# A change to a kernel

A Trainium2 kernel in raw Bass. Each change is traced through the code before it is run; then its result is given, and at the end why.

## The inputs

The reference program's inputs, by name, type and shape:

~~~text
x: float32 [4, 256, 256]
ctx_512: float32 [4, 256, 64]
g_xattn: float32 [2]
g_ffn: float32 [2]
L0_xattn_W_k: float32 [64, 64]
L0_xattn_b_k: float32 [64]
L0_xattn_ln_gamma: float32 [256]
L0_xattn_ln_beta: float32 [256]
L0_ffn_router_w: float32 [8, 256]
L0_ffn_gate_w: float32 [8, 688, 256]
L0_ffn_up_w: float32 [8, 688, 256]
L0_ffn_down_w: float32 [8, 256, 688]
L1_xattn_W: float32 [1, 128]
L1_xattn_b: float32 [1]
L1_ffn_gate_w: float32 [15, 256]
L1_ffn_w1: float32 [15, 176, 256]
L1_ffn_w2: float32 [15, 256, 176]
L1_ffn_w3: float32 [15, 176, 256]
L1_ffn_sw1: float32 [176, 256]
L1_ffn_sw2: float32 [256, 176]
L1_ffn_sw3: float32 [176, 256]
~~~

## The kernel

This version passes the check below. Parts that the changes do not touch are left out, as marked.

~~~python
import concourse.bass as bass
from concourse import mybir
from contextlib import ExitStack
P = 128
B, N, H, D = 4, 256, 256, 64
T = B * N
NT = T // P
NS = NT // 2
AT_ONCE = 4
KH = H // P
HALF = P // 2
E0, F0 = 8, 688
E1, F1 = 15, 176
# ... lines 14 to 52 left out
LN_EPS = 1e-5
# ... lines 54 to 56 left out
UNITS = 4096.0
def build(nc, x, xt, small, vecs, router, const_f, const_h, gu0, wd0, gu1, wd1, out):
# ... lines 59 to 72 left out
    with ctx:
        def sb(name, shape, dt=fp32):
            return ctx.enter_context(nc.sbuf_tensor(name, shape, dt))
        def sem(name):
            return ctx.enter_context(nc.semaphore(name))
# ... lines 78 to 80 left out
        xn, edge, xs = (rows3[:, n * NT * H:(n + 1) * NT * H].rearrange("p (i h) -> p i h", h=H) for n in range(3))
        stage_dn0 = rows3[:, NT * H - WD0:NT * H]
        stage_gu0 = rows3[:, NT * H:NT * H + GU0]
        small_sb = sb("small_sb", [M_ROWS, M_ALL])
        vec_sb = sb("vec_sb", [P, V_ALL])
        router_sb = sb("router_sb", [P, KH, E0 + E1])
        cf = sb("cf", [P, C_ALL])
        ch = sb("ch", [P, H_ALL], fp16)
        neg_mean = sb("neg_mean", [P, B])
        key_sum = sb("key_sum", [P, B])
        floor = sb("floor", [P, NT])
# ... lines 92 to 98 stand in the diff
        values = lower[:, 0:T].rearrange("p (i d) -> p i d", d=P)
        kv = sb("kv", [P, NT, D])
        hh1 = kv[:].rearrange("p i d -> p (i d)")[:, 0:2 * NF1 * FC1].rearrange("p (r f) -> p r f", r=2)
        half_si = sb("half_si", [P, NT])
        half_b = sb("half_b", [P, NT])
        pT = sb("pT", [P, 2, H])
        oT = lower[:, T:2 * T].rearrange("p (i n) -> p i n", n=P)
        z = sb("z", [P, 4, N])
        st = sb("st", [P, NT, 6])
        mv = sb("mv", [P, NT, 2])
        ve = sb("ve", [P, NT])
        rs = sb("rs", [P, NT])
        mx = sb("mx", [P, NT])
        nmx = sb("nmx", [P, NT])
        sm = sb("sm", [P, NT])
        rc = sb("rc", [P, NT])
        cc = sb("cc", [P, NT])
# ... lines 116 to 126 left out
        th_early = hh[:, 0:NS * F1].rearrange("p (i f) -> p i f", f=F1)
# ... lines 128 to 134 left out
        psum = [ctx.enter_context(nc.psum_tensor(f"bank{i}", [P, 512], fp32)) for i in range(8)]
        ident = cf[:, C_ID:C_ID + P]
        x_here = [sem(f"x_here{i}") for i in range(B)]
        xt_here = [sem(f"xt_here{i}") for i in range(B)]
# ... lines 139 to 155 left out
        x2_var, x2_rstd = sem("x2_var"), sem("x2_rstd")
        mix_ready, mixed = sem("mix_ready"), sem("mixed")
        half_shared, gu_copied, z_copied, z_added, late_added = (
            sem("half_shared"), sem("gu_copied"), sem("z_copied"), sem("z_added"), sem("late_added"))
        sj_done, si_done, si_copied, edge_th, edge_c_ready, edge_ready = (
            sem("sj_done"), sem("si_done"), sem("si_copied"), sem("edge_th"), sem("edge_c_ready"), sem("edge_ready"))
# ... lines 162 to 187 left out
        class Mixture:
            def __init__(m, n, experts, tiles, chunks, wide, ahead):
                m.n, m.E, m.S, m.ahead = n, experts, tiles, ahead
                m.chunks, m.wide = chunks, wide
                m.logits = [psum[bank][:, 0:2 * experts].rearrange("p (i e) -> p i e", e=experts)
# ... lines 193 to 199 stand in the diff
                m.shifted, m.exps = sem(f"shifted{n}"), sem(f"exps{n}")
                m.ranks_done = sem(f"ranks_done{n}")
                m.onehots_ready, m.inverse_done = sem(f"onehots_ready{n}"), sem(f"inverse_done{n}")
# ... lines 203 to 207 left out
                m.gu_done, m.th_done, m.h_made = sem(f"gu_done{n}"), sem(f"th_done{n}"), sem(f"h_made{n}")
                m.hT_done = sem(f"hT_done{n}")
                m.hT_copied_a, m.hT_copied_v = sem(f"hT_copied_a{n}"), sem(f"hT_copied_v{n}")
                m.y_done, m.y_copied = sem(f"y_done{n}"), sem(f"y_copied{n}")
                m.y_stored = [sem(f"y_stored{n}{r}") for r in range(RING if n else 0)]
                m.y_here = [sem(f"y_here{n}{b}") for b in range(B)]
# ... lines 214 to 234 left out
        last_tile = work("ends", E0, dt=i32)
        rest, parts = work("rest", 2 * NT), work("parts", 3, 2 * NT, dt=fp16)
# ... lines 237 to 242 stand in the diff
                step(s, s % RING)
        def weights_of(eng, expert, t):
# ... lines 245 to 250 left out
        def since(eng, semaphore, value):
            if value > 0:
                eng.wait_ge(semaphore, value)
# ... lines 254 to 256 left out
        def _(sp):
            for b in range(B):
                sp.dma_start(xT_all[:, b].rearrange("p k n -> p (k n)"), xt_t[:, b]).then_inc(xt_here[b], 16)
                sp.dma_start(xs[:, 2 * b:2 * b + 2, :], x_t[:, 2 * b:2 * b + 2, :]).then_inc(x_here[b], 16)
# ... lines 261 to 270 left out
            for b in range(B):
                sp.wait_ge(x1_made, 2 * b + 2)
                sp.dma_start(sums_t[:, 2 * b:2 * b + 2, :], xs[:, 2 * b:2 * b + 2, :]).then_inc(base_stored, 16)
                sp.wait_ge(mix[0].xn_ready, 2 * b + 2)
                sp.dma_start(rows_t[:, 2 * b:2 * b + 2, :], xn[:, 2 * b:2 * b + 2, :]).then_inc(mix[0].rows_stored, 16)
            sp.dma_start(sums_t[:, NT, :], xs[:, NT - 1, :]).then_inc(base_stored, 16)
# ... lines 277 to 283 left out
            for m in mix:
                if m is mix[1]:
                    for b in range(B):
                        sp.wait_ge(m.xn_ready, 2 * b + 2)
                        sp.dma_start(rows_t[:, 2 * b:2 * b + 2, :],
                                     xn[:, 2 * b:2 * b + 2, :]).then_inc(m.rows_stored, 16)
# ... lines 290 to 303 left out
                if m is mix[0]:
                    sp.wait_ge(y_added, 16 * S0)
                    for b in range(B):
                        sp.dma_start(xs[:, 2 * b:2 * b + 2, :], sums_t[:, 2 * b:2 * b + 2, :]).then_inc(m.y_here[b], 16)
# ... lines 308 to 314 left out
            for i in range(NT):
                sp.wait_ge(mix[1].x_new, i + 1)
                sp.dma_start(out_t[:, i, :], xs[:, i, :]).then_inc(out_stored, 16)
            sp.wait_ge(out_stored, 16 * NT)
        @block.gpsimd
        def _(pool):
            minus_half = cf[:, C_NH:C_NH + 1].to_broadcast([P, 2])
            pool.wait_ge(const_here, 16)
            def rstd(b, var, ready, power=rs):
                pool.wait_ge(var, b + 1)
                nc.gpsimd.tensor_tensor(power[:, 2 * b:2 * b + 2], ve[:, 2 * b:2 * b + 2], minus_half,
                                        ALU.pow).then_inc(ready, 1)
# ... lines 327 to 335 left out
            def scatter(m, s):
                if m.n == 0:
                    since(pool, y_added, 16 * s)
                    nc.gpsimd.indirect_dma_start(
                        out=sums, out_offset=bass.IndirectOffsetOnAxis(ap=m.dst[:, s:s + 1], axis=0),
                        in_=y_sb[:, s % RING, :], in_offset=None, compute_op=ALU.add).then_inc(y_added, 16)
# ... lines 342 to 345 left out
            def ready_to_gather(m):
                pool.wait_ge(m.tokens_ready, 1)
                pool.wait_ge(m.rows_stored, 16 * B)
            def exchange(m, begun):
                lead = m.ahead + 1 + RING
                for t in range(begun, lead):
                    since(pool, m.xT_done, t - RING + 1)
                    gather(m, t)
                pool.wait_ge(m.targets_ready, 1)
                if m.n == 0:
                    pool.wait_ge(base_stored, 16 * (B + 1))
                for s in range(m.S):
                    if s + lead < m.S:
                        pool.wait_ge(m.xT_done, s + lead - RING + 1)
                        gather(m, s + lead)
                    pool.wait_ge(m.y_copied, s + 1)
                    scatter(m, s)
            ready_to_gather(mix[0])
            exchange(mix[0], 0)
            rstd(0, x2_var, x2_rstd)
            rstd(1, x2_var, x2_rstd)
            for b in range(B):
                if b + 2 < B:
                    rstd(b + 2, x2_var, x2_rstd)
                rstd(b, mix[1].var, mix[1].rstd)
            m1 = mix[1]
            ready_to_gather(m1)
            exchange(m1, 0)
        @block.scalar
        def _(act):
            act.dma_start(small_sb[:], small).then_inc(small_here, 16)
            act.dma_start(cf[:], const_f).then_inc(const_here, 16)
            act.dma_start(vec_sb[:], vecs.to_broadcast([P, V_ALL])).then_inc(vec_here, 16)
            def copy_kv(h):
                act.wait_ge(kv_done, h + 1)
                nc.scalar.activation(values[:, 4 * h:4 * h + 4, :].rearrange("p i d -> p (i d)"),
                                     psum[5 - h][:, :], ACT.Copy).then_inc(kv_copied, 1)
            def centre_keys(b):
                act.wait_ge(means_ready, b // 2 + 1)
                nc.scalar.activation(keys[:, b, 0, :], psum[3 + 3 * (b // 2)][:, b % 2 * N:(b % 2 + 1) * N],
                                     ACT.Identity, bias=neg_mean[:, b:b + 1]).then_inc(keys_ready, 1)
            def copy_oT(b):
                act.wait_ge(oT_done, b + 1)
                nc.scalar.activation(oT[:, 2 * b:2 * b + 2, :].rearrange("d i n -> d (i n)"),
                                     psum[2 + 5 * (b % 2)][:, 0:N], ACT.Copy).then_inc(oT_copied, 1)
            def square(b):
                act.wait_ge(sim_done, 2 * b + 2)
                for i in (2 * b, 2 * b + 1):
                    nc.scalar.activation(psum[SCORES[i % 4]][:, 0:N], psum[SCORES[i % 4]][:, 0:N], ACT.Square,
                                         accum_out=squares[:, i:i + 1]).then_inc(s_squared, 1)
            def exps(b):
                act.wait_ge(z_ready, b + 1)
# ... lines 398 to 408 stand in the diff
                nc.scalar.activation(dst, psum[bank][:, 0:H], ACT.Copy).then_inc(m.xnT_copied, 1)
            def edge_tanh(h):
                act.wait_ge(sj_done, h + 1)
                for i in range(4 * h, 4 * h + 4):
# ... lines 413 to 419 stand in the diff
            centre_keys(0)
            centre_keys(1)
# ... lines 422 to 429 left out
            nc.scalar.activation(tg[:], vec_sb[:, V_GX:V_GX + 4], ACT.Tanh).then_inc(gates_done, 1)
# ... lines 431 to 435 left out
            exps(1)
            copy_xnTs0(0)
# ... lines 438 to 450 stand in the diff
                if m.n == 1:
                    nc.scalar.activation(m.L2.rearrange("p i e -> p (i e)"),
                                         m.L2.rearrange("p i e -> p (i e)"), ACT.Exp).then_inc(m.exps, 1)
            route_exps(mix[0])
            act.wait_ge(si_done, 1)
            nc.scalar.activation(half_si[:], psum[5][:, 0:NT], ACT.Copy, scale=0.5).then_inc(si_copied, 1)
            def tanh_half(m, t, r):
                if m.n == 0:
                    for c in range(2):
                        act.wait_ge(m.gu_done, 2 * t + c + 1)
                        since(act, m.h_made, 2 * (t - 1) + c + 1)
                        nc.scalar.activation(th[:, c * CH0:(c + 1) * CH0], psum[2 * c][:, 0:CH0], ACT.Tanh,
                                             scale=0.5).then_inc(m.th_done, 1)
# ... lines 464 to 476 stand in the diff
                expert = second_owner(mix[0], t)
                weights_of(act, expert, t)
                nc.scalar.activation(stage_dn0[0:FC0, :], wdn[0:FC0, bass.ds(expert * WD0, WD0)],
                                     ACT.Copy).then_inc(mix[0].dn_staged, 1)
            m = mix[0]
            act.wait_ge(m.experts_ready, 1)
            act.wait_ge(base_stored, 16 * (B + 1))
            act.wait_ge(m.rows_stored, 16 * B)
            expert = second_owner(m, 0)
            weights_of(act, expert, 0)
            for k in range(KH):
                col = (k * 4 + 2) * CH0
                nc.scalar.activation(stage_gu0[:, col:col + 2 * CH0], wgu[:, bass.ds(expert * GU0 + col, 2 * CH0)],
                                     ACT.Copy).then_inc(first_staged, 1)
            stage_down0(0)
            tanh_half(m, 0, 0)
            def step0(s, r):
# ... lines 494 to 502 left out
                nc.scalar.activation(y_sb[:, r, :], psum[7][:, 0:H], ACT.Copy,
                                     scale=share[:, s:s + 1]).then_inc(m.y_copied, 1)
                if s < m.S - (2 if ONE_LAST else 1):
                    stage_down0(s + 1)
            steps(step0, m.S)
            edge_tanh(1)
            m1 = mix[1]
            def mix_rows(b):
                act.wait_ge(mix_ready, b + 1)
                for i in (2 * b, 2 * b + 1):
                    nc.scalar.activation(xn[:, i, :], xs[:, i, :], ACT.Identity, bias=nmx[:, i:i + 1],
                                         scale=cc[:, i:i + 1]).then_inc(mixed, 1)
# ... lines 515 to 540 stand in the diff
                                     ACT.Copy).then_inc(m1.dn_staged, 1)
            for n, (_, gu_a, gu_z, dn_a, dn_z) in enumerate(second_weights()):
                act.wait_ge(w1_here[n], 16 * (gu_z > gu_a) + 16 * (dn_z > dn_a))
            for i in range(NS):
                copy_hT(m1, i, i % 2)
                if i >= NS - 2:
                    tanh_half(m1, i + 2, i % 2)
                copy_z(i, i)
                if i == 0:
# ... lines 550 to 555 stand in the diff
                    tanh_half(m1, s + (NS + 2), r % 2)
                if s < m1.S:
                    act.wait_ge(m1.y_done, s + (NS + 1))
                    if s >= RING:
                        act.wait_ge(m1.y_stored[r], s * 4 - 4 * r)
                    nc.scalar.activation(y_sb[:, r, :], psum[7][:, 0:H], ACT.Copy).then_inc(m1.y_copied, 1)
                    if s < m1.S - 2:
                        stage_down1(s + 2)
                else:
                    copy_z(NS + s - m1.S, NS + s)
            steps(step1, LATE)
        @block.vector
        def _(dve):
            count = [0]
            def then(instruction):
                count[0] += 1
                instruction.then_inc(dve_step, 1)
                dve.wait_ge(dve_step, count[0])
            def did(instruction):
                count[0] += 1
                instruction.then_inc(dve_step, 1)
                return count[0]
            def after(n):
                dve.wait_ge(dve_step, n)
            def stats(src, b, eps, scale, signal):
                tiles = (2 * b, 2 * b + 1)
                ends = [did(nc.vector.bn_stats(st[:, i, :], src(i))) for i in tiles]
                for i, end in zip(tiles, ends):
                    after(end)
                    last = did(nc.vector.bn_aggr(mv[:, i, :], st[:, i, :]))
                after(last)
                nc.vector.tensor_scalar(ve[:, 2 * b:2 * b + 2], mv[:, 2 * b:2 * b + 2, 1], scale, eps,
                                        ALU.mult, ALU.add).then_inc(signal, 1)
            def rows_of_x(i):
# ... lines 590 to 602 left out
            def key_means(h):
                dve.wait_ge(kvT_done, h + 1)
                then(nc.vector.tensor_reduce(out=key_sum[:, 2 * h:2 * h + 2], in_=key_bank(h), axis=X, op=ALU.add))
                nc.vector.tensor_scalar(neg_mean[:, 2 * h:2 * h + 2], key_sum[:, 2 * h:2 * h + 2], -1.0 / N, None,
                                        ALU.mult).then_inc(means_ready, 1)
            def gamma_keys(b):
                dve.wait_ge(keys_ready, b + 1)
                nc.vector.tensor_tensor(keys[:, b, 1, :], keys[:, b, 0, :], vec_sb[:, V_GAMMA:V_GAMMA + N],
                                        ALU.mult).then_inc(gamma_keys_ready, 1)
            nc.vector.memset(filler, -1.0 / H).then_inc(ones_ready, 1)
# ... lines 613 to 624 left out
            def centre_router():
                dve.wait_ge(router_mean, 1)
                dve.wait_ge(router_here, 16)
# ... lines 628 to 638 stand in the diff
                nc.vector.scalar_tensor_tensor(out=ve[:, two], in0=squares[:, two], scalar=1.0 / N,
                                               in1=floor[:, two], op0=ALU.mult, op1=ALU.add).then_inc(s_var, 1)
            def score_norm(b):
                tiles = (2 * b, 2 * b + 1)
                dve.wait_ge(s_rstd, b + 1)
                for i in tiles:
                    nc.vector.scalar_tensor_tensor(
                        out=z[:, i % 4, :], in0=psum[SCORES[i % 4]][:, N:2 * N], scalar=fs[:, i:i + 1],
                        in1=vec_sb[:, V_BETA:V_BETA + N], op0=ALU.mult, op1=ALU.add).then_inc(z_made, 1)
# ... lines 648 to 651 left out
                nc.vector.tensor_scalar(nmx[:, 2 * b:2 * b + 2], mx[:, 2 * b:2 * b + 2], -1.0, None,
                                        ALU.mult).then_inc(z_ready, 1)
            def attend(b):
# ... lines 655 to 657 left out
                then(nc.vector.tensor_scalar(cc[:, 2 * b:2 * b + 2], rc[:, 2 * b:2 * b + 2], tg[:, 0:1], None,
                                             ALU.mult))
                for i in (2 * b, 2 * b + 1):
                    nc.vector.scalar_tensor_tensor(
                        out=xs[:, i, :], in0=z[:, i % 4, :], scalar=cc[:, i:i + 1], in1=xs[:, i, :],
                        op0=ALU.mult, op1=ALU.add).then_inc(x1_made, 1)
                dve.wait_ge(x1_made, 2 * b + 2)
                stats(rows_of_x, b, LN_EPS, 1.0, mix[0].var)
            score_var(0)
            score_norm(0)
            score_var(1)
# ... lines 669 to 674 stand in the diff
            for b in range(2, B):
# ... lines 676 to 684 stand in the diff
                lt = cf[:, C_LT:C_LT + E1 * E1].rearrange("p (a b) -> p a b", a=E1)[:, 0:E, 0:E]
                slots = cf[:, C_SLOT:C_SLOT + 2 * S1]
                def wide(v):
                    return v.unsqueeze(2).to_broadcast([P, v.shape[1], E])
                def less_best(b):
                    two = slice(2 * b, 2 * b + 2)
                    nc.vector.tensor_tensor(m.L2[:, two], m.logits[b], wide(m.v1[:, two]), ALU.subtract)
                nc.vector.memset(m.A[:, NT, :], 0.0)
                for b in range(B):
                    dve.wait_ge(m.logits_done, 2 * b + 2)
                    ends = [did(nc.vector.max(m.top[:, 2 * b + j, :], m.logits[b][:, j, :])) for j in range(2)]
                    for j, end in enumerate(ends):
                        after(end)
                        last = did(nc.vector.max_index(m.which[:, 2 * b + j, :], m.top[:, 2 * b + j, :],
                                                       m.logits[b][:, j, :]))
# ... lines 700 to 706 stand in the diff
                        m.oh[:, k], slots[:, 0:E].unsqueeze(1).to_broadcast([P, NT, E]),
                        wide(m.which[:, :, k]), ALU.is_equal))
                after(last)
                nc.vector.tensor_tensor(m.A[:, 0:NT, :], m.oh[:, 0], m.oh[:, 1], ALU.add).then_inc(m.picked, 1)
                if m.n == 0:
                    nc.vector.memset(hh1[:, :, F1:NF1 * FC1], 0.0)
# ... lines 713 to 723 stand in the diff
                then(nc.vector.tensor_tensor(m.lt, lt, m.tl.unsqueeze(1).to_broadcast([P, E, E]), ALU.mult))
                then(nc.vector.tensor_reduce(out=m.base, in_=m.lt, axis=X, op=ALU.add))
                then(nc.vector.scalar_tensor_tensor(
                    out=m.R2, in0=m.base.unsqueeze(1).to_broadcast([P, NT, E]), scalar=float(HALF),
                    in1=m.ranks[:, 0:NT, :], op0=ALU.mult, op1=ALU.add))
                then(nc.vector.tensor_tensor(m.w12, m.oh,
                                             m.R2.unsqueeze(1).to_broadcast([P, 2, NT, E]), ALU.mult))
                with nc.allow_low_precision("the places are whole numbers below 4096"):
                    then(nc.vector.tensor_reduce(out=m.place, in_=m.w12.rearrange("p k i e -> p (k i) e"),
                                                 axis=X, op=ALU.add))
# ... lines 734 to 738 left out
                for i in range(2 * NT):
                    nc.vector.tensor_scalar(lo1[:, i, :], ch[:, H_LO:H_LO + P], m.lo[:, i:i + 1], val32[:, i:i + 1],
                                            ALU.is_equal, ALU.mult).then_inc(m.onehots_ready, 1)
# ... lines 742 to 753 left out
            def targets(m):
                if m.n == 0:
                    then(nc.vector.tensor_scalar(m.pad, m.inverse, 0.0, cf[:, C_JUNK:C_JUNK + 1],
                                                 ALU.is_equal, ALU.mult))
                    nc.vector.tensor_tensor(m.dst, m.tok, m.pad, ALU.add).then_inc(m.targets_ready, 1)
                else:
                    then(nc.vector.scalar_tensor_tensor(out=m.pad, in0=m.inverse, scalar=0.0,
                                                        in1=cf[:, C_PAD:C_PAD + m.S], op0=ALU.is_equal, op1=ALU.mult))
                    nc.vector.scalar_tensor_tensor(out=m.dst, in0=m.inverse, scalar=-1.0, in1=m.pad,
                                                   op0=ALU.add, op1=ALU.add).then_inc(m.targets_ready, 1)
# ... lines 764 to 780 left out
            def split_shares(m):
# ... lines 782 to 786 left out
                dve.wait_ge(m.rows_stored, 16 * B)
                for q in range(3):
                    nc.vector.tensor_tensor(split[:, :, q], hi1[:, :, 0:S0],
                                            parts[:, q].unsqueeze(2).to_broadcast([P, 2 * NT, S0]),
                                            ALU.mult).then_inc(shares_ready, 1)
                then(nc.vector.reciprocal(m.pad, m.pad))
            def sum_shares():
# ... lines 794 to 796 left out
                nc.vector.tensor_tensor(share, share, mix[0].pad, ALU.mult).then_inc(shares_done, 1)
            def copy_hT(m, s, r):
                dve.wait_ge(m.hT_done, s + 1)
                nc.vector.tensor_scalar(hT[0:m.wide, 4 * P:NF0 * P], psum[5][0:m.wide, 0:(NF0 - 4) * P], 0.5 / UNITS, None,
                                        ALU.mult).then_inc(m.hT_copied_v, 1)
            def hidden(m, t, r, half_step, halves=(0, 1)):
                if m.n == 0:
                    for c in halves:
                        cols = slice(c * CH0, (c + 1) * CH0)
                        dve.wait_ge(m.th_done, 2 * t + c + 1)
                        nc.vector.scalar_tensor_tensor(out=hh[:, cols], in0=th[:, cols], scalar=1.0,
                                                       in1=psum[2 * c][:, 0:CH0], op0=ALU.add,
                                                       op1=ALU.mult).then_inc(half_step, 1)
                        dve.wait_ge(half_step, 2 * t + c + 1)
                        nc.vector.tensor_tensor(hh[:, cols], hh[:, cols], psum[2 * c + 1][:, 0:CH0],
                                                ALU.mult).then_inc(m.h_made, 1)
                else:
                    cols = slice(r * F1, (r + 1) * F1)
                    dve.wait_ge(m.th_done, t + 1)
                    since(dve, m.hT_done, t - 1)
                    nc.vector.scalar_tensor_tensor(out=hh1[:, r, 0:F1], in0=th[:, cols], scalar=1.0,
                                                   in1=psum[r][:, 0:F1], op0=ALU.add,
                                                   op1=ALU.mult).then_inc(half_step, 1)
                    dve.wait_ge(half_step, t + (1 - NS))
                    nc.vector.tensor_tensor(hh1[:, r, 0:F1], hh1[:, r, 0:F1], psum[r][:, F1:2 * F1],
                                            ALU.mult).then_inc(m.h_made, 1)
            def copy_xT(m, t, r):
                dve.wait_ge(m.xT_done, t + 1)
                nc.vector.tensor_copy(xT[:, r, :], psum[6][:, 0:H]).then_inc(m.xT_copied, 1)
# ... lines 826 to 839 left out
            dve.wait_ge(base_stored, 16 * (B + 1))
# ... lines 841 to 873 left out
            def combine(m, b):
                dve.wait_ge(m.y_here[b], 16)
                ends = [did(nc.vector.scalar_tensor_tensor(
                    out=xs[:, i, :], in0=y_got[:, i, 0, :], scalar=m.c1[:, i:i + 1], in1=xs[:, i, :],
                    op0=ALU.mult, op1=ALU.add)) for i in (2 * b, 2 * b + 1)]
                for i, end in zip((2 * b, 2 * b + 1), ends):
                    after(end)
                    nc.vector.scalar_tensor_tensor(
                        out=xs[:, i, :], in0=y_got[:, i, 1, :], scalar=m.c2[:, i:i + 1], in1=xs[:, i, :],
                        op0=ALU.mult, op1=ALU.add).then_inc(m.x_new, 1)
            m1 = mix[1]
            def second(b):
                dve.wait_ge(mix[0].y_here[b], 16)
                stats(rows_of_x, b, LN_EPS, 1.0, x2_var)
# ... lines 888 to 909 stand in the diff
            for b in range(B):
                if b + 2 < B:
                    second(b + 2)
# ... lines 913 to 921 stand in the diff
                if i < 2:
                    dve.wait_ge(gu_copied, i + 1)
                since(dve, m1.hT_done, i - 1)
                nc.vector.scalar_tensor_tensor(out=hh1[:, i % 2, 0:F1], in0=th_early[:, i, :], scalar=1.0,
                                               in1=gate_up[:, 0:F1], op0=ALU.add, op1=ALU.mult).then_inc(half_shared, 1)
                dve.wait_ge(half_shared, i + 1)
                nc.vector.tensor_tensor(hh1[:, i % 2, 0:F1], hh1[:, i % 2, 0:F1], gate_up[:, F1:2 * F1],
                                        ALU.mult).then_inc(m1.h_made, 1)
            def add_early(i):
                dve.wait_ge(z_copied, i + 1)
                nc.vector.tensor_tensor(xs[:, i, :], edge[:, i, :], xs[:, i, :], ALU.add).then_inc(z_added, 1)
# ... lines 933 to 938 stand in the diff
            for n, (_, gu_a, gu_z, dn_a, dn_z) in enumerate(second_weights()):
                dve.wait_ge(w1_here[n], 16 * (gu_z > gu_a) + 16 * (dn_z > dn_a))
# ... lines 941 to 947 left out
            dve.wait_ge(m1.h_made, NS)
# ... lines 949 to 964 left out
            def add_late(i):
                dve.wait_ge(z_copied, i + 1)
                nc.vector.tensor_tensor(xs[:, i, :], edge[:, i, :], xs[:, i, :], ALU.add).then_inc(late_added, 1)
            dve.wait_ge(z_added, NS)
# ... lines 969 to 974 left out
            dve.wait_ge(late_added, NT - NS)
# ... lines 976 to 978 left out
        def _(pe):
            mm = nc.tensor.matmul
            def turn(dst, src):
                return nc.tensor.transpose(dst, src, cf[:, C_ID:C_ID + P])
# ... lines 983 to 1004 left out
            def score(b):
# ... lines 1006 to 1008 left out
                for i in (2 * b, 2 * b + 1):
                    since(pe, z_made, i - 3)
                    mm(psum[SCORES[i % 4]][:, :], oT[:, i, :], keys[:, b].rearrange("d q n -> d (q n)"), start=True,
                       stop=True).then_inc(sim_done, 1)
            def turn_x1(i):
                pe.wait_ge(x1_made, i + 1)
                since(pe, mix[0].xnT_copied, i - 1)
# ... lines 1016 to 1027 stand in the diff
                for k in range(KH):
                    last = mm(m.logits[i // 2][:, i % 2, :], src[:, k * P:(k + 1) * P], rw[:, k, :],
                              start=(k == 0), stop=(k == KH - 1))
                last.then_inc(m.logits_done, 1)
            def ranks(m):
                pe.wait_ge(m.picked, 1)
                mm(m.ranks, ch[:, H_TRI:H_TRI + P], m.A, start=True, stop=False)
                for i in range(NT):
                    last = mm(m.ranks[:, i + 1:NT + 1, :], ch[:, H_ONE:H_ONE + P],
                              m.A[:, i:i + 1, :].to_broadcast([P, NT - i, m.E]), start=False, stop=(i == NT - 1))
# ... lines 1038 to 1073 left out
            pe.wait_ge(oT_copied, B)
# ... lines 1075 to 1107 left out
            def down(m, s, first, second):
                pe.wait_ge(m.hT_copied_a, s + 1)
# ... lines 1110 to 1175 left out
            def gate_up_shared(r, src):
                def weights(k):
                    return wgu[:, k * 2 * F1:(k + 1) * 2 * F1]
                gate_up1(r, src, weights, weights)
            def gate_up_slots(t, r):
                at = owner(m1, t) * GU1 + GU1
                pe.wait_ge(m1.xT_copied, t + 1)
                pe.wait_ge(m1.gu_staged, t + 1)
                gate_up1(r, xT[:, r, :], lambda k: wgu[:, bass.ds(at + k * 2 * F1, 2 * F1)],
# ... lines 1185 to 1194 stand in the diff
                pe.wait_ge(w1_here[n], 16 * (gu_z > gu_a) + 16 * (dn_z > dn_a))
            for i in range(NS):
                if i >= 2:
                    pe.wait_ge(gu_copied, i - 1)
                    pe.wait_ge(m1.th_done, i - 1)
# ... lines 1200 to 1217 left out
            def step1(s, r):
# ... lines 1219 to 1225 left out
                if s == 0:
                    pe.wait_ge(z_copied, NS)
# ... lines 1228 to 1233 left out
                else:
                    pe.wait_ge(z_copied, NS + s - m1.S)
# ... lines 1236 to 1299 left out
~~~

## The check

Each version is built for the chip and then run in the instruction-level simulator with its race detector on. The run must end, and the outputs must be finite and agree with the reference within bounds. A version can fail by a data race, a semaphore race, a deadlock, NaN or inf, wrong values, a read of memory that it has not written, or a refusal by the build. The simulator fills memory that was never written with NaN and refuses most reads of bytes that still belong to an earlier tile.

## Change 1, to the kernel above

~~~diff
--- before.py
+++ after.py
@@ -92,7 +92,9 @@
         squares = sb("squares", [P, NT])
         fs = sb("fs", [P, NT])
         tg = sb("tg", [P, 4])
-        edge_c = sb("edge_c", [P, 2])
+        edge_c = sb("edge_c", [P, 3])
+        tanh_sum, edge_shift, edge_mean = (sb(x, [P, NT]) for x in ("tanh_sum", "edge_shift", "edge_mean"))
+        z_scale, z_bias = sb("z_scale", [P, NT]), sb("z_bias", [P, NT])
         lower = sb("lower", [P, 2 * T])
         keys = edge.rearrange("d (b q) n -> d b q n", q=2)
         xT_all = xn.rearrange("p (b k) n -> p b k n", k=KH)
@@ -193,7 +195,6 @@
                             for bank in ((2, 7, 0, 1) if n == 0 else (4, 5, 3, 6))]
                 m.ranks = psum[0 if n == 0 else 2][:, 0:(NT + 1) * experts].rearrange("p (i e) -> p i e", e=experts)
                 m.inverse = psum[3][:, 0:tiles]
-                m.terms = sem(f"terms{n}")
                 m.var, m.rstd, m.xn_ready = sem(f"var{n}"), sem(f"rstd{n}"), sem(f"xn_ready{n}")
                 m.xnT_done, m.xnT_copied = sem(f"xnT_done{n}"), sem(f"xnT_copied{n}")
                 m.logits_done, m.picked = sem(f"logits_done{n}"), sem(f"picked{n}")
@@ -237,6 +238,8 @@
         split = rows3[:].bitcast(fp16)[:, 0:2 * NT * 3 * S0].rearrange(
             "p (i q s) -> p i q s", q=3, s=S0)
         turned = psum[7][:, 0:3 * S0]
+        norms_ready, x4_made, x4_squared, z_terms = (
+            sem("norms_ready"), sem("x4_made"), sem("x4_squared"), sem("z_terms"))
         mix = [Mixture(0, E0, S0, NF0, FC0, 1), Mixture(1, E1, S1, NF1, FC1, 2)]
         def steps(step, total):
             for s in range(total):
@@ -398,11 +401,11 @@
                 for i in (2 * b, 2 * b + 1):
                     nc.scalar.activation(z[:, i % 4, :], z[:, i % 4, :], ACT.Exp, bias=nmx[:, i:i + 1],
                                          accum_out=sm[:, i:i + 1]).then_inc(exp_done, 1)
-            def norm_rows(m, b):
-                act.wait_ge(m.terms, b + 1)
+            def norm_rows(b):
+                act.wait_ge(norms_ready, b + 1)
                 for i in (2 * b, 2 * b + 1):
                     nc.scalar.activation(xn[:, i, :], xs[:, i, :], ACT.Identity, bias=off[:, i:i + 1],
-                                         scale=rs[:, i:i + 1]).then_inc(m.xn_ready, 1)
+                                         scale=rs[:, i:i + 1]).then_inc(mix[0].xn_ready, 1)
             def copy_xnT(m, i, dst):
                 act.wait_ge(m.xnT_done, i + 1)
                 bank = 5 - i % 2 if m.n == 0 else i % 2
@@ -413,7 +416,8 @@
                     if i == 0:
                         act.wait_ge(si_copied, 1)
                     nc.scalar.activation(edge[:, i, :], psum[h][:, (i // 2 % 2) * N:(i // 2 % 2 + 1) * N],
-                                         ACT.Tanh, bias=half_si[:, i:i + 1], scale=0.5).then_inc(edge_th, 1)
+                                         ACT.Tanh, bias=half_si[:, i:i + 1], scale=0.5,
+                                         accum_out=tanh_sum[:, i:i + 1]).then_inc(edge_th, 1)
             def copy_xnTs0(b):
                 for i in (2 * b, 2 * b + 1):
                     copy_xnT(mix[0], i, xT[:, i % 2, :])
@@ -438,13 +442,13 @@
             square(3)
             exps(2)
             copy_xnTs0(1)
-            norm_rows(mix[0], 0)
+            norm_rows(0)
             exps(3)
             copy_xnTs0(2)
-            norm_rows(mix[0], 1)
+            norm_rows(1)
             copy_xnTs0(3)
-            norm_rows(mix[0], 2)
-            norm_rows(mix[0], 3)
+            norm_rows(2)
+            norm_rows(3)
             def route_exps(m):
                 act.wait_ge(m.shifted, 1)
                 nc.scalar.activation(m.ed, m.d, ACT.Exp).then_inc(m.exps, 1)
@@ -464,13 +468,14 @@
                 else:
                     act.wait_ge(m.gu_done, t + 1)
                     since(act, m.h_made, t - 1)
+                    late = t - m.S
                     nc.scalar.activation(th[:, r * F1:(r + 1) * F1], psum[r][:, 0:F1], ACT.Tanh,
-                                         scale=0.5).then_inc(m.th_done, 1)
+                                         scale=rs[:, late:late + 1] if late >= NS else 1.0).then_inc(m.th_done, 1)
             def copy_hT(m, s, r):
                 act.wait_ge(m.hT_done, s + 1)
                 n = min(4, m.chunks) * P
                 nc.scalar.activation(hT[0:m.wide, 0:n], psum[4][0:m.wide, 0:n], ACT.Copy,
-                                     scale=0.5 / UNITS if m.n == 0 else 0.5).then_inc(m.hT_copied_a, 1)
+                                     scale=0.5 / UNITS if m.n == 0 else 2.0).then_inc(m.hT_copied_a, 1)
             def second_owner(m, t):
                 return act.value_load(m.owner[0:1, bass.ds(2 * t + 1, 1)], min_val=0, max_val=m.E - 1)
             def stage_down0(t):
@@ -515,26 +520,44 @@
             def copy_xnTs(b):
                 for i in (2 * b, 2 * b + 1):
                     copy_xnT(m1, i, xnT[:, i, :])
+            def squares4(b):
+                act.wait_ge(x4_made, 2 * b + 2)
+                for i in (2 * b, 2 * b + 1):
+                    nc.scalar.activation(xn[:, i, :], xs[:, i, :], ACT.Square,
+                                         accum_out=squares[:, i:i + 1]).then_inc(x4_squared, 1)
+            def half_norm(b):
+                act.wait_ge(m1.rstd, b + 1)
+                for i in (2 * b, 2 * b + 1):
+                    nc.scalar.activation(xn[:, i, :], xs[:, i, :], ACT.Copy,
+                                         scale=rs[:, i:i + 1]).then_inc(m1.xn_ready, 1)
             mix_rows(0)
             mix_rows(1)
+            copy_xnTs(0)
             mix_rows(2)
-            norm_rows(m1, 0)
+            squares4(0)
+            copy_xnTs(1)
             mix_rows(3)
-            for b in range(1, B):
-                norm_rows(m1, b)
-                copy_xnTs(b - 1)
-            copy_xnTs(B - 1)
+            squares4(1)
+            copy_xnTs(2)
+            squares4(2)
+            copy_xnTs(3)
+            squares4(3)
+            for b in range(B):
+                half_norm(b)
             def act_on_shared(i):
                 act.wait_ge(m1.gu_done, i + 1)
-                nc.scalar.activation(th_early[:, i, :], psum[i % 2][:, 0:F1], ACT.Tanh, scale=0.5).then_inc(m1.th_done, 1)
+                nc.scalar.activation(th_early[:, i, :], psum[i % 2][:, 0:F1], ACT.Tanh,
+                                     scale=rs[:, i:i + 1]).then_inc(m1.th_done, 1)
                 if i < 2:
                     nc.scalar.activation(gu_copy[:, i, :], psum[i][:, 0:2 * F1], ACT.Copy).then_inc(gu_copied, 1)
             for i in range(NS):
                 act_on_shared(i)
-            route_exps(m1)
             def copy_z(i, t):
                 act.wait_ge(m1.y_done, t + 1)
-                nc.scalar.activation(edge[:, i, :], psum[7][:, 0:H], ACT.Copy, scale=tg[:, 3:4]).then_inc(z_copied, 1)
+                if i == 0:
+                    act.wait_ge(z_terms, 1)
+                nc.scalar.activation(edge[:, i, :], psum[7][:, 0:H], ACT.Identity, bias=z_bias[:, i:i + 1],
+                                     scale=z_scale[:, i:i + 1]).then_inc(z_copied, 1)
             def stage_down1(t):
                 expert = second_owner(m1, t)
                 nc.scalar.activation(stage_dn1[0:FC1, t % 2, :], wdn[0:FC1, bass.ds(expert * WD1 + WD1, WD1)],
@@ -550,6 +573,8 @@
                     act.wait_ge(m1.experts_ready, 1)
                 if i < 2:
                     stage_down1(i)
+                if i == 1:
+                    route_exps(m1)
             def step1(s, r):
                 copy_hT(m1, s + NS, r)
                 if s < LATE - 2:
@@ -628,11 +653,11 @@
                 nc.vector.tensor_tensor(router_sb[:], router_sb[:],
                                         psum[7][:, N:N + E0 + E1].unsqueeze(1).to_broadcast([P, KH, E0 + E1]),
                                         ALU.add).then_inc(router_ready, 1)
-            def norm_terms(b, rstd, signal):
+            def norm_terms(b):
                 two = slice(2 * b, 2 * b + 2)
-                dve.wait_ge(rstd, b + 1)
+                dve.wait_ge(mix[0].rstd, b + 1)
                 nc.vector.scalar_tensor_tensor(out=off[:, two], in0=mv[:, two, 0], scalar=-1.0, in1=rs[:, two],
-                                               op0=ALU.mult, op1=ALU.mult).then_inc(signal, 1)
+                                               op0=ALU.mult, op1=ALU.mult).then_inc(norms_ready, 1)
             def score_var(b):
                 two = slice(2 * b, 2 * b + 2)
                 dve.wait_ge(s_squared, 2 * b + 2)
@@ -669,6 +694,7 @@
             score_norm(1)
             dve.wait_ge(gates_done, 1)
             nc.vector.tensor_scalar(edge_c[:, 0:1], tg[:, 1:2], 0.3, None, ALU.mult)
+            nc.vector.tensor_scalar(edge_c[:, 2:3], tg[:, 1:2], -0.3 / H, None, ALU.mult)
             nc.vector.tensor_scalar(edge_c[:, 1:2], tg[:, 1:2], 0.4, None, ALU.mult).then_inc(edge_c_ready, 1)
             centre_router()
             attend(0)
@@ -676,9 +702,9 @@
                 score_var(b)
                 score_norm(b)
                 attend(b - 1)
-                norm_terms(b - 2, mix[0].rstd, mix[0].terms)
+                norm_terms(b - 2)
             attend(B - 1)
-            norm_terms(B - 2, mix[0].rstd, mix[0].terms)
+            norm_terms(B - 2)
             nc.vector.tensor_copy(val32[:], cf[:, C_VAL:C_VAL + 2 * NT])
             def route(m):
                 E = m.E
@@ -700,7 +726,9 @@
                     if m.n == 1 and b < 2:
                         less_best(b)
                     if m.n == 0 and b == 1:
-                        norm_terms(B - 1, mix[0].rstd, mix[0].terms)
+                        norm_terms(B - 1)
+                    if m.n == 1 and b == 1:
+                        half_var(2)
                 after(last)
                 for k in range(2):
                     last = did(nc.vector.tensor_tensor(
@@ -713,11 +741,12 @@
                 if m.n == 1:
                     less_best(2)
                     less_best(3)
+                    half_var(3)
                 if m.n == 0:
                     then(nc.vector.tensor_tensor(m.d, m.v2, m.v1, ALU.subtract))
                     nc.vector.tensor_tensor(m.d, m.d, rs[:], ALU.mult).then_inc(m.shifted, 1)
                 else:
-                    nc.vector.tensor_tensor(m.d, m.v2, m.v1, ALU.subtract).then_inc(m.shifted, 1)
+                    nc.vector.tensor_tensor(m.d, m.v2, m.v1, ALU.subtract)
                 dve.wait_ge(m.ranks_done, 1)
                 then(nc.vector.tensor_scalar(m.filled, m.ranks[:, NT, :], float(HALF - 1), None, ALU.add))
                 then(nc.vector.tensor_scalar(m.tl, m.filled, 6, None, ALU.logical_shift_right))
@@ -888,22 +917,28 @@
             def mix_terms(b):
                 two = slice(2 * b, 2 * b + 2)
                 dve.wait_ge(x2_rstd, b + 1)
-                then(nc.vector.tensor_scalar(rc[:, two], rs[:, two], edge_c[:, 1:2], None, ALU.mult))
-                nc.vector.tensor_scalar(cc[:, two], rc[:, two], 1.0, None, ALU.add)
-                nc.vector.scalar_tensor_tensor(out=nmx[:, two], in0=mv[:, two, 0], scalar=-1.0, in1=rc[:, two],
+                then(nc.vector.tensor_scalar(cc[:, two], rs[:, two], edge_c[:, 1:2], 1.0, ALU.mult, ALU.add))
+                nc.vector.scalar_tensor_tensor(out=nmx[:, two], in0=mv[:, two, 0], scalar=-1.0, in1=cc[:, two],
                                                op0=ALU.mult, op1=ALU.mult).then_inc(mix_ready, 1)
             def add_edge(b):
                 dve.wait_ge(edge_ready, 2 * b + 2)
                 for i in (2 * b, 2 * b + 1):
                     dve.wait_ge(mixed, i + 1)
-                    last = did(nc.vector.tensor_tensor(xs[:, i, :], edge[:, i, :], xn[:, i, :], ALU.add))
-                after(last)
-                stats(rows_of_x, b, LN_EPS, 1.0, m1.var)
+                    nc.vector.tensor_tensor(xs[:, i, :], edge[:, i, :], xn[:, i, :], ALU.add).then_inc(x4_made, 1)
+            def half_var(b):
+                two = slice(2 * b, 2 * b + 2)
+                dve.wait_ge(x4_squared, 2 * b + 2)
+                nc.vector.tensor_scalar(ve[:, two], squares[:, two], 4.0 / H, 4.0 * LN_EPS,
+                                        ALU.mult, ALU.add).then_inc(m1.var, 1)
             dve.wait_ge(edge_c_ready, 1)
-            for i in range(NT):
-                dve.wait_ge(edge_th, i + 1)
-                nc.vector.tensor_scalar(edge[:, i, :], edge[:, i, :], edge_c[:, 0:1], edge_c[:, 0:1],
-                                        ALU.mult, ALU.add).then_inc(edge_ready, 1)
+            for h in range(2):
+                four = slice(4 * h, 4 * h + 4)
+                dve.wait_ge(edge_th, 4 * h + 4)
+                then(nc.vector.tensor_scalar(edge_shift[:, four], tanh_sum[:, four], edge_c[:, 2:3], None, ALU.mult))
+                for i in range(4 * h, 4 * h + 4):
+                    nc.vector.tensor_scalar(edge[:, i, :], edge[:, i, :], edge_c[:, 0:1], edge_shift[:, i:i + 1],
+                                            ALU.mult, ALU.add).then_inc(edge_ready, 1)
+                nc.vector.tensor_scalar(edge_mean[:, four], edge_shift[:, four], -1.0, edge_c[:, 0:1], ALU.mult, ALU.add)
             second(0)
             second(1)
             mix_terms(0)
@@ -913,9 +948,17 @@
                 if b + 1 < B:
                     mix_terms(b + 1)
                 add_edge(b)
-                if b >= 1:
-                    norm_terms(b - 1, m1.rstd, m1.terms)
-            norm_terms(B - 1, m1.rstd, m1.terms)
+                if b >= 2:
+                    half_var(b - 2)
+            def scale_scores():
+                dve.wait_ge(m1.rstd, B)
+                nc.vector.scalar_tensor_tensor(out=m1.d, in0=m1.d, scalar=2.0, in1=rs[:], op0=ALU.mult, op1=ALU.mult)
+                nc.vector.scalar_tensor_tensor(
+                    out=m1.L2, in0=m1.L2, scalar=2.0, in1=rs[:].unsqueeze(2).to_broadcast([P, NT, E1]),
+                    op0=ALU.mult, op1=ALU.mult).then_inc(m1.shifted, 1)
+                nc.vector.tensor_tensor(z_bias[:], mv[:, :, 0], edge_mean[:], ALU.add)
+                nc.vector.scalar_tensor_tensor(out=z_scale[:], in0=rs[:], scalar=tg[:, 3:4], in1=rs[:],
+                                               op0=ALU.mult, op1=ALU.mult).then_inc(z_terms, 1)
             def hidden_early(i):
                 gate_up = gu_copy[:, i, :] if i < 2 else psum[i % 2][:, 0:2 * F1]
                 dve.wait_ge(m1.th_done, i + 1)
@@ -933,6 +976,7 @@
             route(m1)
             hidden_early(0)
             tokens(m1)
+            scale_scores()
             hidden_early(1)
             owners(m1)
             dve.wait_ge(m1.experts_ready, 1)
@@ -1016,12 +1060,12 @@
                 for k in range(KH):
                     last = turn(psum[5 - i % 2][:, k * P:(k + 1) * P], xs[:, i, k * P:(k + 1) * P])
                 last.then_inc(mix[0].xnT_done, 1)
-            def turn_xn(m, i):
-                pe.wait_ge(m.xn_ready, i + 1)
-                since(pe, m.xnT_copied, i - 1)
+            def turn_x4(i):
+                pe.wait_ge(x4_made, i + 1)
+                since(pe, mix[1].xnT_copied, i - 1)
                 for k in range(KH):
-                    last = turn(psum[i % 2][:, k * P:(k + 1) * P], xn[:, i, k * P:(k + 1) * P])
-                last.then_inc(m.xnT_done, 1)
+                    last = turn(psum[i % 2][:, k * P:(k + 1) * P], xs[:, i, k * P:(k + 1) * P])
+                last.then_inc(mix[1].xnT_done, 1)
             def logits(m, i, src):
                 pe.wait_ge(m.xnT_copied, i + 1)
                 rw = router_sb[:, :, 0:E0] if m.n == 0 else router_sb[:, :, E0:E0 + E1]
@@ -1185,10 +1229,10 @@
                          lambda k: stage_gu1[:, t % 2, k * 2 * F1:(k + 1) * 2 * F1])
             pe.wait_ge(mix[0].y_copied, S0)
             pe.wait_ge(edge_th, NT)
-            turn_xn(m1, 0)
+            turn_x4(0)
             for i in range(NT):
                 if i + 1 < NT:
-                    turn_xn(m1, i + 1)
+                    turn_x4(i + 1)
                 logits(m1, i, xnT[:, i, :])
             ranks(m1)
             for n, (_, gu_a, gu_z, dn_a, dn_z) in enumerate(second_weights()):
~~~

### Trace

1. Diff inventory, in order.
- `edge_c` grows to three columns. New SBUF tiles are `tanh_sum`, `edge_shift`, `edge_mean`, `z_scale` and `z_bias`, each [P, 8].
- `m.terms` is dropped for both mixtures. New semaphores are `norms_ready`, `x4_made`, `x4_squared` and `z_terms`.
- `norm_rows` and `norm_terms` now serve mixture 0 only.
- `edge_tanh` also accumulates into `tanh_sum`.
- `tanh_half` and `act_on_shared` use scale `rs` or 1.0. `copy_hT` uses 2.0 for mixture 1.
- ScalarE gains `squares4` and `half_norm`, in a new order with `copy_xnTs`. `copy_z` uses `z_bias` and `z_scale`. `route_exps(m1)` moves later.
- VectorE: `mix_terms` gives centred rows, `add_edge` signals `x4_made` and no longer calls `stats`, and `half_var` produces `m1.var`. `half_var(2)` and `half_var(3)` sit in `route`. The edge loop works in halves. `scale_scores` is new.
- PE: `turn_x4` transposes `xs` through banks 0 and 1 instead of `xn`.
- The Pool stream has no hunk.

2. Sizes. The new tiles add 5 × 32 + 4 = 164 bytes per partition. Semaphores grow by a net two. The total of neither can be formed from the printed lines, and the growth is small.

3. Is the mean algebra right? `mix_terms` gives `cc = 0.4g*rs + 1` and `nmx = -mean*cc`, so `mixed` is the old row minus the x2 mean. The edge becomes `c0*th + edge_shift`, where `edge_shift = -c0*sum/H`, so it is centred. The old edge had mean `c0*sum/H + c0`, which is exactly `edge_mean = -edge_shift + c0`. `z_bias = mv mean + edge_mean` returns both means at `copy_z`. The values agree.

4. Is the scale algebra right? `ve = 4*sum/H + 4*eps`, so pow −0.5 gives rstd/2. For shared rows the gate is raw and `tanh(rs*g)` equals tanh of half the normalised gate. The wanted product factor is 0.5*rstd² = 2*rs², supplied by 2.0 in `copy_hT` and `rs*rs*tg` in `z_scale`. For slot rows, `half_norm` halves gate and up, so tanh takes 1.0 and the output factor is 0.5*4 = 2.0. In `tanh_half`, `late = t - m.S` reaches NS only for late shared tiles. Logit differences take `2.0*rs`. These close.

5. Operand legality. A Copy with a per-partition scale already appears as `scale=share[:, s:s + 1]`, and Identity takes a bias column. `squares4` reads and writes SBUF. `edge_c[:, 2:3]` is written before the instruction that increments `edge_c_ready`, and VectorE waits for that before the edge loop.

6. Can `squares4` overwrite `xn[:, i]` while it is read? It waits `x4_made >= 2b+2`, incremented by the `add_edge` instruction that reads `xn[:, i]`. PE now reads `xs` there. `half_norm` comes later on ScalarE. That access is ordered.

7. The removed block: `add_edge(b)` used to call `stats(..., m1.var)`, so `m1.var` reached 1 during VectorE trip b = 0. Now `m1.var` is incremented only in `half_var`, first called in trip b = 2. Who waits on it? The unchanged Pool lines do: `rstd(b, mix[1].var, mix[1].rstd)` in each trip, which in trips 0 and 1 comes after `rstd(b + 2, x2_var, x2_rstd)`. `rstd` begins with `pool.wait_ge(var, b + 1)`.

8. VectorE by hand, B = 4. Before the loop, `second(0)` and `second(1)` bring `x2_var` to 2, and `mix_terms(0)` needs `x2_rstd >= 1`.
- b = 0: `second(2)` makes `x2_var` 3, `mix_terms(1)` waits `x2_rstd >= 2`, then `add_edge(0)`. No `half_var`.
- b = 1: `second(3)` makes `x2_var` 4, `mix_terms(2)` waits `x2_rstd >= 3`, then `add_edge(1)`. No `half_var`.
- b = 2: `mix_terms(3)` waits `x2_rstd >= 4`; only after it come `add_edge(2)` and `half_var(0)`.

9. Pool by hand. `rstd(0, x2_var, ...)` and `rstd(1, x2_var, ...)` bring `x2_rstd` to 2. Loop b = 0: `rstd(2, ...)` brings it to 3, then `rstd(0, mix[1].var, ...)` waits `m1.var >= 1`. Loop b = 1 would run `rstd(3, ...)` and bring `x2_rstd` to 4, but lies behind that wait.

10. Do the two meet? VectorE in trip 2 waits for `x2_rstd` = 4 with the value at 3. Pool holds the increment behind `m1.var >= 1`, whose first increment is in `half_var(0)`, behind VectorE's wait. Neither stream can skip its own wait. Could another line break the cycle? The calls in `route` come after this loop, and the printed Pool loop is the source of the fourth `x2_rstd`. The printed VectorE lines run without a gap from `for b in range(B)` through `mix_terms(b + 1)` to `half_var(b - 2)`, so no omitted line sits between. The cycle is closed by order alone, on every schedule.

11. Would the rest of ScalarE run? `mix_rows(3)` waits `mix_ready >= 4`, from `mix_terms(3)`, so ScalarE stops there with `squares4(0)` already done. The squares for `half_var(0)` are therefore available; only the VectorE position blocks it.

12. Remaining places. `half_var(2)` in `route` needs `x4_squared >= 6`, from `squares4(2)`, which needs transposes of tiles 4 and 5 and not the route; no second cycle is seen. In `scale_scores`, `m1.d` and `m1.L2` were written well before intervening `then` waits. Whether `tokens` of mixture 1 needs `m.exps` is in lines left out and stays open.

13. Weighing. The arithmetic and the buffer reuse hold where visible. The wait cycle between `mix_terms(3)` on VectorE and `rstd(0, mix[1].var, ...)` on Pool is certain and comes before any output is stored. The forecast is a deadlock.

Verdict before the run: it deadlocks (chance of passing: 3 in 100).

### Result

The version deadlocked.

~~~text
DeadlockException: Deadlock detected!
simulate(): machine quiescent with 24 timeline(s) still parked — deadlock:
  core 0 I-1313: parked on SemWait { wait: SyncWait { sync_type: semaphore, id: 159, ant_name: Some("mix_ready"), wait_mode: sem_ge_imm, wait_value: Some(4), wait_reg: None }, receive_overhead_ns: 8 }
  core 0 I-190: parked on SemWait { wait: SyncWait { sync_type: semaphore, id: 216, ant_name: Some("xn_ready1"), wait_mode: sem_ge_imm, wait_value: Some(2), wait_reg: None }, receive_overhead_ns: 0 }
  core 0 I-3386: parked on SemWait { wait: SyncWait { sync_type: semaphore, id: 158, ant_name: Some("x2_rstd"), wait_mode: sem_ge_imm, wait_value: Some(4), wait_reg: None }, receive_overhead_ns: 7 }
[cut]
~~~

## Trying a fix

Steps 7 to 10 found this fault. In the message VectorE is I-3386, at `x2_rstd` 4 in `mix_terms(3)`, and ScalarE is I-1313, at `mix_ready` 4; Pool's wait on `var1` is not printed before the cut. Pool must issue all four `x2_rstd` increments before its first `m1.var` wait.

~~~diff
--- before.py
+++ after.py
@@ -366,9 +366,7 @@
             ready_to_gather(mix[0])
             exchange(mix[0], 0)
-            rstd(0, x2_var, x2_rstd)
-            rstd(1, x2_var, x2_rstd)
             for b in range(B):
-                if b + 2 < B:
-                    rstd(b + 2, x2_var, x2_rstd)
+                rstd(b, x2_var, x2_rstd)
+            for b in range(B):
                 rstd(b, mix[1].var, mix[1].rstd)
             m1 = mix[1]
~~~

The fourth `x2_rstd` now needs only `x2_var` 4, which `second(3)` supplies before VectorE's wait. The later writes of `rs` stay safe: `half_var(b)` follows `x4_squared`, `x4_made`, `mixed` and `mix_ready`, hence the reads in `mix_terms(b)`. The count of increments is unchanged. The remaining risk is a use of `exps1` in left-out lines of `tokens` or `owners`, or a numerical fault hidden so far; a pass is more likely than not. Chance of passing: 85 in 100.

The patched version passed the check.

The run confirms that the wait cycle is gone; the patched version was not run on a chip. The patch cures the fault and keeps the change. It holds no `m1.var` wait back, since `x2_var` reaches 4 before VectorE's first `m1.var` increment anyway. The cause's "must issue all four" holds only with VectorE's order kept: calling `half_var(0)` after `add_edge(1)` in trip 1 would also break the cycle.

## Why change 1 failed

The rule comes from the code: each engine's stream passes its waits in order, so an increment behind a wait that is never met never comes. Before the change, `stats` inside `add_edge(0)` raised `m1.var` in trip 0, ahead of `mix_terms(3)`, and Pool got through. A chip would hang too (not run); the Trainium skill's page on debugging hangs lists unsatisfiable semaphore waits as a cause.

The trace in hindsight. The forecast was right. Steps 7 to 10 decided it, and step 11 correctly placed ScalarE. The 164 bytes and the net two semaphores recount correctly. Step 12 left open whether `tokens` of mixture 1 needs `m.exps`, on lines left out. The deadlocked run does not reach that point; the patched version keeps that order and passed, so no such need blocks it.

To carry over. When a producer of a semaphore is moved later in its stream, replay every stream that waits on it, and check that no increment needed by the producer, or by a wait now ahead of it, is queued behind that wait.
